# A change to a kernel

A Trainium2 kernel in raw Bass. Each change is traced through the code before it is run; then its result is given, and at the end why.

## The inputs

From the reference program:

~~~python
kernel_name = 'mk_lm_tower_d1_tok_ids256_r4_a9478b'
~~~

The reference program's inputs, by name, type and shape:

~~~text
x: int32 [128, 128]
L0_tok_emb_table: float32 [25001, 64]
L0_tok_geo_table: float32 [25001, 64]
L0_tok_visit_table: float32 [25001, 24]
L0_tok_w_item: float32 [64, 64]
L0_tok_b_item: float32 [64]
L0_tok_w_geo: float32 [64, 64]
L0_tok_b_geo: float32 [64]
L0_tok_w_visit: float32 [24, 64]
L0_tok_b_visit: float32 [64]
L0_tok_w_fuse: float32 [192, 64]
L0_tok_b_fuse: float32 [64]
L0_tok_ln_gamma: float32 [64]
L0_tok_ln_beta: float32 [64]
L0_attn_Wq: float32 [64, 64]
L0_attn_bq: float32 [64]
L0_attn_Wk: float32 [64, 64]
L0_attn_bk: float32 [64]
L0_attn_Wv: float32 [64, 64]
L0_attn_bv: float32 [64]
L0_attn_Wo: float32 [64, 64]
L0_attn_bo: float32 [64]
L0_ffn_attention_mask: float32 [8, 1, 1, 1024]
L0_ffn_wr: float32 [64, 1]
L0_ffn_br: float32 [1]
L0_ffn_w1: float32 [64, 256]
L0_ffn_b1: float32 [256]
L0_ffn_w2: float32 [256, 64]
L0_ffn_b2: float32 [64]
~~~

## The kernel

This version passes the check below. Parts that the changes do not touch are left out, as marked.

~~~python
from contextlib import ExitStack
import concourse.bass as bass
from concourse import mybir
F32 = mybir.dt.float32
F32R = mybir.dt.float32r
BF16 = mybir.dt.bfloat16
I32 = mybir.dt.int32
ALU = mybir.AluOpType
ACT = mybir.ActivationFunctionType
AX = mybir.AxisListType.X
P = 128
D = 64
VD = 24
FEAT = 2 * D + VD
HEADS = 4
HD = D // HEADS
VC = 32
HID = 4 * D
GB = 4
NG = P // GB
GT = GB * P
ROW = P // HEADS
KEEP = P // 2 - 1
LN_EPS = 1e-5
SCALE = HD ** -0.5
LOWEST = -3.0e38
FIRST = 4
TAIL = P - GB * 4
PARTS = ((0, TAIL), (TAIL, P))
DVE_SUMS = ((0, 16), (16, 8), (24, 8), (32, 8), (40, 8), (48, 8), (TAIL, 8), (P - GB, GB))
POOL_SUMS = ((56, 8), (64, 8), (72, 8), (80, 8), (88, 8), (96, 8), (104, 8), (TAIL + 8, 4))
ACT_SCALES = (1, 2, 3)
STORES = "PPPDDPPPPDDDDPDD"
_COLS = [
# ... lines 35 to 44 left out
PACKED = _at
def build(nc, ids, table, packed, out):
    with ExitStack() as ctx:
        def sb(name, shape, dt=F32):
            return ctx.enter_context(nc.sbuf_tensor(name, shape, dt))
        def sem(name):
            return ctx.enter_context(nc.semaphore(name))
        wt = sb("wt", [P, PACKED])
        w = {n: wt[:, a:b] for n, (a, b) in COL.items()}
        wo_part = sb("wo_part", [P, 3, D], BF16)
        wo_rest = sb("wo_rest", [P, 2, D])
        ident = w["ident"]
        ident_bf = sb("ident_bf", [P, P], BF16)
        ones = sb("ones", [P, P])
        g_tenth = sb("g_tenth", [P, D])
        b_tenth = sb("b_tenth", [P, D])
        ids_sb = sb("ids_sb", [P, P], I32)
        idx_all = sb("idx_all", [P, P], I32)
        valid = sb("valid", [P, P])
        R = sb("R", [P, P, D])
        Y = sb("Y", [P, P, D])
        W = sb("W", [P, P])
        idx = [sb(f"idx{p}", [P, GB], I32) for p in range(2)]
        G = [sb(f"G{p}", [P, GB, FEAT]) for p in range(2)]
        gv = sb("gv", [P, GB, VD])
        ig_in = sb("ig_in", [P, GT])
        vi_in = sb("vi_in", [P, P])
        cat = sb("cat", [P, GT])
        catv = sb("catv", [P, 2 * P])
        fused = sb("fused", [P, 2 * P])
        st1, st2, st3 = (sb(f"st{n}", [P, GB, 6]) for n in (1, 2, 3))
        mv1, mv2, mv3 = (sb(f"mv{n}", [P, GB, 2]) for n in (1, 2, 3))
        ve1, ve2, ve3 = (sb(f"ve{n}", [P, GB]) for n in (1, 2, 3))
        rs1, rs2, rs3 = (sb(f"rs{n}", [P, GB]) for n in (1, 2, 3))
        rm1 = sb("rm1", [P, GB])
        minus_half = sb("minus_half", [P, GB])
        c1 = sb("c1", [P, GB, D])
        t1 = sb("t1", [P, GB, D])
        s1 = sb("s1", [P, GB, D])
        u = sb("u", [P, GB, D])
        u0 = sb("u0", [P, GB, D])
        c2 = sb("c2", [P, GB, D])
        x2 = sb("x2", [P, GB, D])
        x2t = sb("x2t", [P, 2 * P])
        q_s = [sb(f"q_s{p}", [P, GT]) for p in range(2)]
        k_s = [sb(f"k_s{p}", [P, GT]) for p in range(2)]
        V = [sb(f"V{p}", [P, GB, HEADS, VC]) for p in range(2)]
        neg_max = sb("neg_max", [P, P])
        max_t = sb("max_t", [GB * HEADS, P])
        prob = sb("prob", [P, GB, HEADS, P])
        pv_t = sb("pv_t", [P, GT])
        rsum = sb("rsum", [P, GB, HEADS])
        o = sb("o", [P, GB, P], BF16)
        o_t = sb("o_t", [P, GT], BF16)
        c3 = sb("c3", [P, GB, D])
        x3 = sb("x3", [P, GB, D])
        x3t = sb("x3t", [P, 2 * P])
        xw = sb("xw", [P, GB, D])
        hid = sb("hid", [P, 2, GT])
        table_for = sb("table_for", [1, 2])
        wt_rank = sb("wt_rank", [P, P])
        left = sb("left", [P, P])
        top = sb("top", [P, 8])
        over = sb("over", [P, P])
        equal = sb("equal", [P, P])
        order = sb("order", [P, P])
        room = sb("room", [P, 1])
        coef_t = sb("coef_t", [P, P])
        coef = sb("coef", [P, P])
        psum = ctx.enter_context(nc.psum_tensor("psum", [P, 8, 512], F32))
        bank = [psum[:, n, :] for n in range(8)]
        ids_in = sem("ids_in")
        consts_in = sem("consts_in")
        consts_ready = sem("consts_ready")
        zeros_ready = sem("zeros_ready")
        ids_ready = sem("ids_ready")
        gathered = [sem(f"gathered{p}") for p in range(2)]
        S = {n: sem(n) for n in (
            "idx_ready", "gv_ready", "gt_ready", "vt_ready", "gt_out", "vt_out", "ig_ready",
            "vi_ready",
            "cat_ready", "catv_ready", "fu_ready", "fused_ready", "ft_ready",
            "st1_ready", "mv1_ready", "ve1_ready", "rs1_ready", "rm1_ready", "c1_ready", "t1_ready", "s1_ready", "c2_ready", "c3_ready",
            "u0_ready", "u_ready", "h1_ready", "st2_ready", "mv2_ready",
            "ve2_ready", "rs2_ready", "x2_ready",
            "xt_ready", "x2t_ready", "q_ready", "k_ready", "v_ready",
# ... lines 130 to 135 left out
        )}
        wT_ready, vector_step, coefT_ready, cT_ready, coef_ready = (
            sem(n) for n in ("wT_ready", "vector_step", "coefT_ready", "cT_ready", "coef_ready"))
        scaled, summed, pool_scaled, pool_summed = (
            sem(n) for n in ("scaled", "summed", "pool_scaled", "pool_summed"))
        act_scaled = sem("act_scaled")
        stored = sem("stored")
        passed = sem("passed")
        def wait(eng, name, per, g, k=None, alone=False):
            k = per if k is None else k
            if type(g) is int:
                if g < 0:
                    return
                if g >= NG:
                    g, k = NG - 1, per
            eng.wait_ge(S[name], g * per + k)
            if alone and type(g) is not int:
                eng.sem_inc(passed, 1)
        def ends(eng, name, per, g, k=None, alone=False):
            if type(g) is int:
                wait(eng, name, per, g, k, alone)
        def on(g):
            return type(g) is not int or 0 <= g < NG
        def of(tile, g):
            return tile[:, bass.ds(g * GB, GB)]
        def pipeline(eng, step, ahead=2):
            turns = (NG - ahead - FIRST) // 2
            for i in range(-2, FIRST):
                step(i, i % 2, i // 2)
            with eng.Fori(0, turns) as t:
                for odd in range(2):
                    step(t * 2 + (FIRST + odd), odd, t + FIRST // 2)
            for i in range(FIRST + 2 * turns, NG - 2):
                step(i, i % 2, i // 2)
        def late(i):
            return type(i) is int and i >= NG
        def ffn_bank(d):
            return 1 if late(d + 1) else 6
        Q_BANKS, K_BANKS = (3, 4), (1, 2)
        def two_banks(banks, part=0):
            first, last = banks
            return psum[:, first:last + 1, part * 2 * P:(part + 1) * 2 * P]
        def by_row(tile):
            return tile.rearrange("p (r n) -> p r n", r=2)
        def slot(s):
            at = s % 2 * 2 + s // 2
            return slice(at * P, (at + 1) * P), at
        def wo_bank(e):
            return bank[3] if late(e + 1) else bank[6]
        block = ctx.enter_context(nc.Block())
        @block.sync
        def _(sp):
            sp.dma_start(ids_sb[:, :], ids).then_inc(ids_in, 16)
            sp.dma_start(wt[:, :], packed).then_inc(consts_in, 16)
            sp.wait_ge(zeros_ready, 3)
            def step(i, odd, half):
                c = i
                if on(c):
                    wait(sp, "max_t_ready", 1, c)
                    sp.dma_start(q_s[odd][HD:P:ROW, :].rearrange("h (b q) -> h b q", b=GB),
                                 max_t[:, :]).then_inc(S["max_row_in"], 16)
            pipeline(sp, step)
            step(NG - 2, 0, NG // 2 - 1)
            step(NG - 1, 1, NG // 2 - 1)
            def store(first, count):
                sp.dma_start(out[first:first + count, :, :].rearrange("b t d -> t b d"),
                             R[:, first:first + count, :]).then_inc(stored, 16)
            n_dve = n_pool = 0
            for who in STORES:
                if who == "D":
                    sp.wait_ge(summed, n_dve + 1)
                    store(*DVE_SUMS[n_dve])
                    n_dve += 1
                else:
                    sp.wait_ge(pool_summed, n_pool + 1)
                    store(*POOL_SUMS[n_pool])
                    n_pool += 1
            sp.wait_ge(stored, 16 * len(STORES))
        @block.gpsimd
        def _(pool):
            def fetch(g, par):
                wait(pool, "idx_ready", 1, g, alone=True)
                wait(pool, "gt_ready", 1, g - 2, alone=True)
                wait(pool, "gv_ready", 1, g - 2, alone=True)
                wait(pool, "u_ready", 1, g - 2, alone=True)
                for b in range(GB):
                    pool.indirect_dma_start(
                        G[par][:, b, :], None, table,
                        bass.IndirectOffsetOnAxis(ap=idx[par][:, b:b + 1], axis=0),
                    ).then_inc(gathered[par], 16)
            def rstd(ve, rs, src, dst, g):
                wait(pool, src, 1, g, alone=True)
                pool.tensor_tensor(rs[:, :], ve[:, :], minus_half[:, :], ALU.pow
                                   ).then_inc(S[dst], 1)
            def base(g, par):
                wait(pool, "h1_ready", 1, g - 1, alone=True)
                pool.tensor_tensor(
                    u0[:, :, :], of(valid, g).unsqueeze(2).to_broadcast([P, GB, D]),
                    b_tenth[:, :].unsqueeze(1).to_broadcast([P, GB, D]), ALU.mult
                ).then_inc(S["u0_ready"], 1)
                wait(pool, "u0_ready", 1, g, alone=True)
                pool.tensor_tensor(u[:, :, :], u0[:, :, :], G[par][:, :, 0:D], ALU.add
                                   ).then_inc(S["u_ready"], 1)
            def visit(g, par, g_half):
                pool.wait_ge(gathered[par], g_half * 64 + 64)
                wait(pool, "vt_ready", 1, g - 1, alone=True)
                pool.tensor_copy(gv[:, :, :], G[par][:, :, 2 * D:FEAT]).then_inc(S["gv_ready"], 1)
            pool.wait_ge(ids_ready, 2)
            fetch(0, 0)
            pool.memset(minus_half[:, :], -0.5)
            pool.memset(neg_max[:, :], 0.0)
            pool.memset(o[:, :, :], 0.0).then_inc(zeros_ready, 1)
            pool.wait_ge(zeros_ready, 1)
            pool.memset(o[:, :, D:D + 1], 1.0).then_inc(zeros_ready, 1)
            for p in range(2):
                pool.memset(V[p][:, :, :, HD + 1:VC], 0.0)
                last = pool.memset(V[p][:, :, :, HD:HD + 1], 1.0)
            last.then_inc(zeros_ready, 1)
            visit(0, 0, 0)
            pool.wait_ge(consts_ready, 1)
            base(0, 0)
            def add_routed(n):
                first, count = POOL_SUMS[n]
                part = slice(first, first + count)
                pool.tensor_tensor(Y[:, part, :], Y[:, part, :],
                                   coef[:, part].unsqueeze(2).to_broadcast([P, count, D]),
                                   ALU.mult).then_inc(pool_scaled, 1)
                pool.wait_ge(pool_scaled, n + 1)
                pool.tensor_tensor(R[:, part, :], R[:, part, :], Y[:, part, :], ALU.add
                                   ).then_inc(pool_summed, 1)
            def weighted(d):
                wait(pool, "x3_ready", 1, d, alone=True)
                wait(pool, "w_ready", 1, d - 1, alone=True)
                pool.tensor_tensor(xw[:, :, :], x3[:, :, :],
                                   w["wr"].unsqueeze(1).to_broadcast([P, GB, D]), ALU.mult
                                   ).then_inc(S["xw_ready"], 1)
            def add_x3(d):
                wait(pool, "x3_ready", 1, d, alone=True)
                pool.tensor_tensor(of(R, d), of(R, d), x3[:, :, :], ALU.add
                                   ).then_inc(S["r_ready"], 1)
            def step(i, odd, half):
                a, d, nxt = i + 2, i - 2, i + 3
                if on(d):
                    rstd(ve3, rs3, "ve3_ready", "rs3_ready", d)
                if on(nxt):
                    fetch(nxt, 1 - odd)
                if on(a):
                    rstd(ve1, rs1, "ve1_ready", "rs1_ready", a)
                if on(nxt):
                    visit(nxt, 1 - odd, half + 1 + odd)
                if on(d):
                    weighted(d)
                if on(d):
                    add_x3(d)
                if on(nxt):
                    base(nxt, 1 - odd)
                if on(a):
                    rstd(ve2, rs2, "ve2_ready", "rs2_ready", a)
            pipeline(pool, step, ahead=3)
            rstd(ve3, rs3, "ve3_ready", "rs3_ready", NG - 4)
            weighted(NG - 4)
            add_x3(NG - 4)
            rstd(ve3, rs3, "ve3_ready", "rs3_ready", NG - 3)
            weighted(NG - 3)
            add_x3(NG - 3)
            pool.wait_ge(coef_ready, 1)
            wait(pool, "y_ready", 1, TAIL // GB - 1)
            add_routed(0)
            rstd(ve3, rs3, "ve3_ready", "rs3_ready", NG - 2)
            weighted(NG - 2)
            add_x3(NG - 2)
            add_routed(1)
            add_routed(2)
            rstd(ve3, rs3, "ve3_ready", "rs3_ready", NG - 1)
            weighted(NG - 1)
            add_x3(NG - 1)
            add_routed(3)
            add_routed(4)
            add_routed(5)
            add_routed(6)
            pool.wait_ge(coef_ready, 2)
            wait(pool, "y_ready", 1, NG - 2)
            add_routed(7)
        @block.scalar
        def _(act):
            def scale_routed(n):
                act.wait_ge(coef_ready, 1)
                wait(act, "y_ready", 1, TAIL // GB - 1)
                first, count = DVE_SUMS[n]
                for q in range(first, first + count):
                    last = act.activation(Y[:, q, :], Y[:, q, :], ACT.Copy, scale=coef[:, q:q + 1])
                last.then_inc(act_scaled, 1)
            act.wait_ge(consts_ready, 1)
            act.wait_ge(zeros_ready, 3)
            def exponentials(c, h):
                ends(act, "pv_ready", 1, c - 1)
                wait(act, "st_ready", HEADS, c, h + 1)
                act.activation(prob[:, :, h, :], bank[h].rearrange("p (b q) -> p b q", b=GB),
                               ACT.Exp, scale=SCALE).then_inc(S["prob_ready"], 1)
            def hidden(d, m):
                ends(act, "f2_ready", 1, d - 1)
                wait(act, "f1_ready", 4, d)
                act.activation(by_row(hid[:, m, :]), two_banks((ffn_bank(d), ffn_bank(d) + 1), m),
                               ACT.Gelu_apprx_tanh, bias=w["b_1"][:, m:m + 1]
                               ).then_inc(S["hid_ready"], 1)
            def gathered_out(a):
                wait(act, "gt_ready", 1, a)
                act.activation(ig_in[:, :], bank[4][:, :], ACT.Copy).then_inc(S["gt_out"], 1)
            def visits_out(a):
                wait(act, "vt_ready", 1, a)
                act.activation(vi_in[0:GB * VD, :], bank[5][0:GB * VD, 0:P], ACT.Copy
                               ).then_inc(S["vt_out"], 1)
            def item_geo(a):
                wait(act, "ig_ready", 1, a)
                act.activation(cat[:, :], bank[6][:, :], ACT.Gelu, bias=w["b_ig"]
                               ).then_inc(S["cat_ready"], 1)
            def visit(a):
                wait(act, "vi_ready", 1, a)
                act.activation(catv[:, :], bank[7][:, 0:2 * P], ACT.Gelu, bias=w["b_vi"]
                               ).then_inc(S["catv_ready"], 1)
            def values_out(e):
                wait(act, "pv_ready", 1, e)
                act.activation(pv_t[:, :], bank[5][:, :], ACT.Copy
                               ).then_inc(S["pvt_out"], 1)
            def x2_out(b):
                wait(act, "xt_ready", 1, b)
                ends(act, "v_ready", 1, b - 1)
                act.activation(x2t[:, :], bank[4][:, 0:2 * P], ACT.Copy).then_inc(S["x2t_ready"], 1)
            def fuse(a):
                wait(act, "fu_ready", 1, a)
                ends(act, "ft_ready", 1, a - 1)
                act.activation(fused[:, :], bank[6][:, 0:2 * P], ACT.Gelu, bias=w["b_fu"]
                               ).then_inc(S["fused_ready"], 1)
            def maxima_out(c):
                wait(act, "mt_ready", 1, c)
                ends(act, "max_row_in", 16, c - 1)
                act.activation(max_t[:, :], bank[0][0:GB * HEADS, 0:P], ACT.Copy
                               ).then_inc(S["max_t_ready"], 1)
            def x3_out(d):
                wait(act, "x3t_ready", 1, d)
                act.activation(x3t[:, :], bank[ffn_bank(d) + 1][:, 0:2 * P], ACT.Copy
                               ).then_inc(S["x3t_out"], 1)
            def load_for_ffn():
                act.activation(table_for[0:1, 0:1], ident[0:1, 0:1], ACT.Gelu_apprx_tanh)
            def queries_out(b, odd):
                wait(act, "q_ready", 2, b)
                ends(act, "st_ready", HEADS, b - 2)
                act.activation(by_row(q_s[1 - odd][:, :]), two_banks(Q_BANKS),
                               ACT.Identity, bias=w["b_q"]).then_inc(S["qs_ready"], 1)
            def load_for_exp():
                act.activation(table_for[0:1, 1:2], ident[0:1, 0:1], ACT.Exp)
            def step(i, odd, half):
                a, b, c, e, d = i + 2, i + 1, i, i - 1, i - 2
                if on(e):
                    exponentials(e, 2)
                if on(e):
                    exponentials(e, 3)
                if on(e):
                    exponentials(e, 0)
                if on(e):
                    exponentials(e, 1)
                if on(a):
                    gathered_out(a)
                if on(a):
                    visits_out(a)
                if on(a):
                    item_geo(a)
                if on(a):
                    visit(a)
                if on(e):
                    values_out(e)
                if on(b):
                    x2_out(b)
                if on(a):
                    fuse(a)
                if on(c):
                    maxima_out(c)
                if on(d):
                    x3_out(d)
                if on(d):
                    load_for_ffn()
                if on(b):
                    queries_out(b, odd)
                if on(d):
                    hidden(d, 0)
                if on(d):
                    hidden(d, 1)
            pipeline(act, step)
            exponentials(NG - 3, 2)
            exponentials(NG - 3, 3)
            exponentials(NG - 3, 0)
            exponentials(NG - 3, 1)
            values_out(NG - 3)
            x2_out(NG - 1)
            maxima_out(NG - 2)
            x3_out(NG - 4)
            load_for_ffn()
            queries_out(NG - 1, 0)
            hidden(NG - 4, 0)
            hidden(NG - 4, 1)
            exponentials(NG - 2, 2)
            exponentials(NG - 2, 3)
            exponentials(NG - 2, 0)
            exponentials(NG - 2, 1)
            x3_out(NG - 3)
            values_out(NG - 2)
            load_for_ffn()
            maxima_out(NG - 1)
            hidden(NG - 3, 0)
            hidden(NG - 3, 1)
            load_for_exp()
            exponentials(NG - 1, 0)
            exponentials(NG - 1, 1)
            exponentials(NG - 1, 2)
            exponentials(NG - 1, 3)
            values_out(NG - 1)
            x3_out(NG - 2)
            load_for_ffn()
            hidden(NG - 2, 0)
            hidden(NG - 2, 1)
            scale_routed(1)
            x3_out(NG - 1)
            scale_routed(2)
            hidden(NG - 1, 0)
            hidden(NG - 1, 1)
            scale_routed(3)
        @block.vector
        def _(dve):
            dve.wait_ge(ids_in, 16)
            dve.tensor_scalar(idx_all[:, :], ids_sb[:, :], 0, 25000, ALU.max, ALU.min
                              ).then_inc(ids_ready, 1)
            dve.tensor_scalar(valid[:, :], ids_sb[:, :], 0, None, ALU.not_equal
                              ).then_inc(ids_ready, 1)
            dve.wait_ge(ids_ready, 2)
            dve.tensor_copy(idx[0][:, :], of(idx_all, 0)).then_inc(S["idx_ready"], 1)
            dve.memset(ones[:, :], 1.0)
            dve.wait_ge(consts_in, 16)
            dve.tensor_copy(wo_part[:, 0, :], w["w_o"])
            dve.tensor_copy(ident_bf[:, :], ident)
            dve.tensor_scalar(g_tenth[:, :], w["gamma"], 0.1, None, ALU.mult)
            dve.tensor_scalar(b_tenth[:, :], w["beta"], 0.1, None, ALU.mult
                              ).then_inc(vector_step, 1)
            dve.wait_ge(vector_step, 1)
            dve.tensor_tensor(wo_rest[:, 0, :], w["w_o"], wo_part[:, 0, :], ALU.subtract
                              ).then_inc(vector_step, 1)
            dve.wait_ge(vector_step, 2)
            dve.tensor_copy(wo_part[:, 1, :], wo_rest[:, 0, :]).then_inc(vector_step, 1)
            dve.wait_ge(vector_step, 3)
            dve.tensor_tensor(wo_rest[:, 1, :], wo_rest[:, 0, :], wo_part[:, 1, :], ALU.subtract
                              ).then_inc(vector_step, 1)
            dve.wait_ge(vector_step, 4)
            dve.tensor_copy(wo_part[:, 2, :], wo_rest[:, 1, :]).then_inc(consts_ready, 1)
            setup_steps = 4
            dve.wait_ge(consts_ready, 1)
            dve.wait_ge(zeros_ready, 3)
            def stats(src, st, done, g):
                for b in range(GB):
                    last = dve.bn_stats(st[:, b, :], src(b))
                last.then_inc(S[done], 1)
            def means(st, mv, st_done, mv_done, g):
                wait(dve, st_done, 1, g, alone=True)
                for b in range(GB):
                    last = dve.bn_aggr(mv[:, b, :], st[:, b, :])
                last.then_inc(S[mv_done], 1)
            def variances(mv, ve, mv_done, ve_done, g):
                wait(dve, mv_done, 1, g)
                dve.tensor_scalar(ve[:, :], mv[:, :, 1], LN_EPS, None, ALU.add
                                  ).then_inc(S[ve_done], 1)
            def over_features(column):
                return column.unsqueeze(2).to_broadcast([P, GB, D])
            def center(dst, src, mv, done, g):
                wait(dve, "mv" + done[1:], 1, g)
                dve.tensor_tensor(dst[:, :, :], src, over_features(mv[:, :, 0]), ALU.subtract
                                  ).then_inc(S[done], 1)
            def scale(dst, src, rs, done):
                dve.tensor_tensor(dst[:, :, :], src[:, :, :], over_features(rs[:, :]), ALU.mult
                                  ).then_inc(S[done], 1)
            def kept(g):
                return lambda s: R[:, bass.ds(g * GB + s, 1), :].rearrange("p b d -> p (b d)")
            ft = bank[5][:, 0:GB * D].rearrange("p (b d) -> p b d", b=GB)
            n = [setup_steps]
            def done(ins):
                n[0] += 1
                ins.then_inc(vector_step, 1)
                dve.wait_ge(vector_step, n[0])
            def take_weights(part):
                rows = slice(0, PARTS[part][1] - PARTS[part][0])
                dve.wait_ge(wT_ready, part + 1)
                done(dve.tensor_scalar(wt_rank[rows, :], bank[4 * (1 - part)][rows, 0:P],
                                       w["br"][rows, :], None, ALU.add))
            def rounds(part, r0, r1):
                rows = slice(0, PARTS[part][1] - PARTS[part][0])
                for r in range(r0, r1):
                    src = left if r else wt_rank
                    done(dve.max(top[rows, :], src[rows, :]))
                    done(dve.match_replace(left[rows, :], top[rows, :], src[rows, :], LOWEST))
            def select(part):
# ... lines 533 to 536 left out
                done(dve.tensor_scalar(equal[rows, :], wt_rank[rows, :], least, None,
                                       ALU.is_equal))
                dve.tensor_reduce(room[rows, :], over[rows, :], AX, ALU.add, negate=True)
                done(dve.tensor_tensor_scan(order[rows, :], ones[rows, :],
                                            equal[rows, :], 0.0, ALU.mult, ALU.add))
                done(dve.tensor_scalar(room[rows, :], room[rows, :], float(KEEP), None, ALU.add))
                done(dve.scalar_tensor_tensor(order[rows, :], order[rows, :], room[rows, :],
                                              equal[rows, :], ALU.is_le, ALU.mult))
                done(dve.tensor_tensor(order[rows, :], order[rows, :], over[rows, :], ALU.add))
                dve.tensor_tensor(coef_t[rows, :], order[rows, :], wt_rank[rows, :], ALU.mult
                                  ).then_inc(coefT_ready, 1)
            def take_coef(part):
                dve.wait_ge(cT_ready, part + 1)
                first, end = PARTS[part]
                dve.tensor_copy(coef[:, first:end], bank[4][:, 0:end - first]
                                ).then_inc(coef_ready, 1)
                dve.wait_ge(coef_ready, part + 1)
            def add_routed(n):
                first, count = DVE_SUMS[n]
                part = slice(first, first + count)
                if n in ACT_SCALES:
                    dve.wait_ge(act_scaled, ACT_SCALES.index(n) + 1)
                else:
                    dve.tensor_tensor(Y[:, part, :], Y[:, part, :],
                                      coef[:, part].unsqueeze(2).to_broadcast([P, count, D]),
                                      ALU.mult).then_inc(scaled, 1)
                    dve.wait_ge(scaled, n + 1 - sum(m < n for m in ACT_SCALES))
                dve.tensor_tensor(R[:, part, :], R[:, part, :], Y[:, part, :], ALU.add
                                  ).then_inc(summed, 1)
            def ffn_out(d):
                wait(dve, "f2_ready", 1, d)
                dve.tensor_tensor(
                    of(Y, d), bank[ffn_bank(d) + 1][:, 0:GB * D].rearrange("p (b d) -> p b d", b=GB),
                    w["b2"].unsqueeze(1).to_broadcast([P, GB, D]), ALU.add
                ).then_inc(S["y_ready"], 1)
            def residual(d):
                wait(dve, "wo_ready", 1, d)
                dve.tensor_tensor(of(R, d), of(R, d),
                                  wo_bank(d)[:, 0:GB * D].rearrange("p (b d) -> p b d", b=GB),
                                  ALU.add).then_inc(S["h2_ready"], 1)
            def maxima(c, heads):
                for h in heads:
                    wait(dve, "s_ready", HEADS, c, h + 1)
                    dve.tensor_reduce(neg_max[:, GB * h:GB * h + GB],
                                      bank[h].rearrange("p (b k) -> p b k", b=GB),
                                      AX, ALU.max, negate=True).then_inc(S["max_ready"], 1)
            pv = bank[5][:, :].rearrange("p (b h d) -> p b h d", b=GB, h=HEADS)
            def next_indices(n, odd):
                dve.tensor_copy(idx[1 - odd][:, :], of(idx_all, n)
                                ).then_inc(S["idx_ready"], 1)
            def norm2(b):
                wait(dve, "rs2_ready", 1, b)
                ends(dve, "xt_ready", 1, b - 1)
                wait(dve, "c2_ready", 1, b)
                scale(x2, c2, rs2, "x2_ready")
            def norm3(d):
                wait(dve, "rs3_ready", 1, d)
                ends(dve, "r_ready", 1, d - 1)
                ends(dve, "x3t_ready", 1, d - 1)
                wait(dve, "c3_ready", 1, d)
                scale(x3, c3, rs3, "x3_ready")
            def sums(e):
                wait(dve, "pb_ready", 1, e)
                dve.reciprocal(rsum[:, :, :], pv[:, :, :, HD]).then_inc(S["rsum_ready"], 1)
            def divide(e):
                wait(dve, "rsum_ready", 1, e)
                ends(dve, "ot_ready", 1, e - 1)
                dve.tensor_tensor(
                    o[:, :, 0:D].rearrange("p b (h d) -> p b h d", h=HEADS), pv[:, :, :, 0:HD],
                    rsum[:, :, :].unsqueeze(3).to_broadcast([P, GB, HEADS, HD]), ALU.mult
                ).then_inc(S["o_ready"], 1)
            def keys_out(b, odd):
                wait(dve, "k_ready", 2, b)
                ends(dve, "st_ready", HEADS, b - 2)
                dve.tensor_scalar(by_row(k_s[1 - odd][:, :]), two_banks(K_BANKS), w["b_k"],
                                  None, ALU.add).then_inc(S["ks_ready"], 1)
            def attention_out(e):
                wait(dve, "ot_ready", 1, e)
                dve.tensor_copy(o_t[:, :], bank[0][:, 0:2 * P].bitcast(BF16)
                                ).then_inc(S["o_t_ready"], 1)
            def with_gamma(a):
                wait(dve, "c1_ready", 1, a)
                dve.tensor_tensor(t1[:, :, :], c1[:, :, :],
                                  g_tenth[:, :].unsqueeze(1).to_broadcast([P, GB, D]), ALU.mult
                                  ).then_inc(S["t1_ready"], 1)
            def v_out(b, odd):
                wait(dve, "v_ready", 1, b)
                ends(dve, "pv_ready", 1, b - 2)
                dve.tensor_tensor(
                    V[1 - odd][:, :, :, 0:HD],
                    bank[4][:, 0:GB * D].rearrange("p (b h d) -> p b h d", b=GB, h=HEADS),
                    w["bv"].rearrange("p (h d) -> p h d", h=HEADS).unsqueeze(1).to_broadcast(
                        [P, GB, HEADS, HD]), ALU.add).then_inc(S["v_out"], 1)
            def masked(a):
                wait(dve, "t1_ready", 1, a, alone=True)
                ends(dve, "u_ready", 1, a)
                wait(dve, "rs1_ready", 1, a, alone=True)
                dve.tensor_tensor(rm1[:, :], rs1[:, :], of(valid, a), ALU.mult
                                  ).then_inc(S["rm1_ready"], 1)
            def norm1(a):
                wait(dve, "rm1_ready", 1, a, alone=True)
                scale(s1, t1, rm1, "s1_ready")
            def rows(a):
                wait(dve, "s1_ready", 1, a)
                dve.tensor_tensor(of(R, a), s1[:, :, :], u[:, :, :], ALU.add
                                  ).then_inc(S["h1_ready"], 1)
            def sums3(e):
                wait(dve, "h2_ready", 1, e, alone=True)
                stats(kept(e), st3, "st3_ready", e)
            def route(d):
                wait(dve, "xw_ready", 1, d)
                dve.tensor_reduce(of(W, d), xw[:, :, :], AX, ALU.add
                                  ).then_inc(S["w_ready"], 1)
            def step(i, odd, half):
                a, b, c, e, d = i + 2, i + 1, i, i - 1, i - 2
                if on(i + 3):
                    next_indices(i + 3, odd)
                if on(d):
                    center(c3, of(R, d), mv3, "c3_ready", d)
                if on(b):
                    norm2(b)
                if on(d):
                    norm3(d)
                if on(c):
                    maxima(c, (1,))
                if on(e):
                    sums(e)
                if on(e):
                    divide(e)
                if on(b):
                    keys_out(b, odd)
                if on(e):
                    attention_out(e)
                if on(a):
                    wait(dve, "ft_ready", 1, a, alone=True)
                    stats(lambda s: ft[:, s, :], st1, "st1_ready", a)
                if on(a):
                    means(st1, mv1, "st1_ready", "mv1_ready", a)
                if on(a):
                    variances(mv1, ve1, "mv1_ready", "ve1_ready", a)
                if on(a):
                    center(c1, ft, mv1, "c1_ready", a)
                if on(a):
                    with_gamma(a)
                if on(b):
                    v_out(b, odd)
                if on(a):
                    masked(a)
                if on(a):
                    norm1(a)
                if on(e):
                    residual(e)
                if on(a):
                    rows(a)
                if on(e):
                    sums3(e)
                if on(a):
                    wait(dve, "h1_ready", 1, a, alone=True)
                    stats(kept(a), st2, "st2_ready", a)
                if on(e):
                    means(st3, mv3, "st3_ready", "mv3_ready", e)
                if on(a):
                    means(st2, mv2, "st2_ready", "mv2_ready", a)
                if on(d):
                    ffn_out(d)
                if on(a):
                    variances(mv2, ve2, "mv2_ready", "ve2_ready", a)
                if on(e):
                    variances(mv3, ve3, "mv3_ready", "ve3_ready", e)
                if on(b):
                    maxima(b, (0,))
                if on(b):
                    maxima(b, (2,))
                if on(a):
                    center(c2, of(R, a), mv2, "c2_ready", a)
                if on(b):
                    maxima(b, (3,))
                if on(d):
                    route(d)
            pipeline(dve, step, ahead=3)
            take_weights(0)
            center(c3, of(R, NG - 4), mv3, "c3_ready", NG - 4)
            norm2(NG - 1)
            norm3(NG - 4)
            maxima(NG - 2, (1,))
            sums(NG - 3)
            divide(NG - 3)
            keys_out(NG - 1, 0)
            attention_out(NG - 3)
            rounds(0, 0, 4)
            v_out(NG - 1, 0)
            residual(NG - 3)
            sums3(NG - 3)
            means(st3, mv3, "st3_ready", "mv3_ready", NG - 3)
            ffn_out(NG - 4)
            variances(mv3, ve3, "mv3_ready", "ve3_ready", NG - 3)
            center(c3, of(R, NG - 3), mv3, "c3_ready", NG - 3)
            route(NG - 4)
            rounds(0, 4, 6)
            norm3(NG - 3)
            maxima(NG - 1, (0, 1, 2, 3))
            sums(NG - 2)
            divide(NG - 2)
            attention_out(NG - 2)
            rounds(0, 6, KEEP // 8)
            select(0)
            residual(NG - 2)
            sums3(NG - 2)
            means(st3, mv3, "st3_ready", "mv3_ready", NG - 2)
            variances(mv3, ve3, "mv3_ready", "ve3_ready", NG - 2)
            center(c3, of(R, NG - 2), mv3, "c3_ready", NG - 2)
            ffn_out(NG - 3)
            route(NG - 3)
            take_coef(0)
            norm3(NG - 2)
            sums(NG - 1)
# ... lines 753 to 758 left out
            variances(mv3, ve3, "mv3_ready", "ve3_ready", NG - 1)
            center(c3, of(R, NG - 1), mv3, "c3_ready", NG - 1)
            wait(dve, "r_ready", 1, TAIL // GB - 1)
            add_routed(0)
# ... lines 763 to 780 left out
        def _(pe):
            pe.wait_ge(consts_ready, 1)
            pe.wait_ge(zeros_ready, 3)
            mm = nc.tensor.matmul
            def attention_t(e):
                wait(pe, "o_ready", 1, e)
                wait(pe, "max_t_ready", 1, e + 1)
                for s in range(GB):
                    last = mm(bank[0][:, s * D:(s + 1) * D].bitcast(BF16),
                              o[:, s, :], ident_bf[:, :], start=True, stop=True,
                              is_transpose=True)
                last.then_inc(S["ot_ready"], 1)
# ... lines 793 to 804 left out
            def ffn_second(d):
                wait(pe, "hid_ready", 2, d)
                for s in range(GB):
                    for m in range(2):
                        last = mm(bank[ffn_bank(d) + 1][:, s * D:(s + 1) * D],
                                  hid[:, m, slot(s)[0]], w["w_2"][:, m * D:(m + 1) * D],
                                  start=(m == 0), stop=(m == 1))
                last.then_inc(S["f2_ready"], 1)
            def weights_t(part):
                first, end = PARTS[part]
                wait(pe, "w_ready", 1, end // GB - 1)
                wait(pe, "v_out", 1, NG - 2 + part)
                mm(bank[4 * (1 - part)][0:end - first, 0:P], W[:, first:end], ident,
                   start=True, stop=True, is_transpose=True).then_inc(wT_ready, 1)
            def coefficients(part):
                rows = slice(0, PARTS[part][1] - PARTS[part][0])
                pe.wait_ge(coefT_ready, part + 1)
                mm(bank[4][:, rows], coef_t[rows, :], ident[rows, rows],
                   start=True, stop=True, is_transpose=True).then_inc(cT_ready, 1)
            def values(odd):
                for s in range(GB):
                    for h in range(HEADS):
                        last = mm(bank[5][h * VC:(h + 1) * VC, s * P:(s + 1) * P],
                                  V[1 - odd][:, s, h, :], prob[:, slot(s)[1], h, :],
                                  start=True, stop=True, tile_position=(0, h * VC))
                last.then_inc(S["pv_ready"], 1)
            def values_back(e):
                wait(pe, "pvt_out", 1, e)
                for s in range(GB):
                    last = mm(bank[5][:, s * P:(s + 1) * P], pv_t[:, s * P:(s + 1) * P], ident,
                              start=True, stop=True, is_transpose=True)
                last.then_inc(S["pb_ready"], 1)
            def scores_t(odd, at):
                tok = slice(at * P, (at + 1) * P)
                for h in range(HEADS):
                    rows = slice(ROW * h, ROW * h + ROW)
                    last = mm(bank[h][:, tok], k_s[odd][rows, tok], q_s[odd][rows, tok],
                              start=True, stop=True, tile_position=(ROW * h, 0))
                    if at == GB - 1:
                        last.then_inc(S["st_ready"], 1)
            def gathered_t(a, odd, half):
                pe.wait_ge(gathered[odd], (half + 1) * 64 + 64)
                wait(pe, "v_out", 1, a - 2)
                for s in range(GB):
                    last = mm(bank[4][:, s * P:(s + 1) * P], G[odd][:, s, 0:2 * D], ident,
                              start=True, stop=True, is_transpose=True)
                last.then_inc(S["gt_ready"], 1)
            def visits_t(a):
                wait(pe, "gv_ready", 1, a)
                wait(pe, "c1_ready", 1, a - 1)
                mm(bank[5][0:GB * VD, 0:P], gv[:, :, :].rearrange("p b d -> p (b d)"), ident,
                   start=True, stop=True, is_transpose=True).then_inc(S["vt_ready"], 1)
            def scores(c, odd):
                wait(pe, "ks_ready", 1, c)
# ... lines 859 to 868 left out
            def item_geo(a):
                wait(pe, "gt_out", 1, a)
                wait(pe, "h2_ready", 1, a - 4)
                mm(bank[6][:, :], w["w_ig"], ig_in[:, :], start=True, stop=True
                   ).then_inc(S["ig_ready"], 1)
            def visit(a):
                wait(pe, "vt_out", 1, a)
                wait(pe, "y_ready", 1, a - 5)
                for n in range(2):
                    last = mm(bank[7][:, n * P:(n + 1) * P],
                              w["w_vi"][0:GB * VD, n * P:(n + 1) * P], vi_in[0:GB * VD, :],
                              start=True, stop=True)
                last.then_inc(S["vi_ready"], 1)
            def values_of(e, odd):
                ends(pe, "prob_ready", GB, e)
                ends(pe, "v_out", 1, e)
                wait(pe, "vt_out", 1, e + 3)
                values(odd)
# ... lines 887 to 895 left out
            def x2_t(b):
                wait(pe, "x2_ready", 1, b)
                ends(pe, "gt_out", 1, b + 1)
                for j in range(2):
                    last = mm(bank[4][:, j * P:(j + 1) * P],
                              x2[:, 2 * j:2 * j + 2, :].rearrange("p r d -> p (r d)"),
                              ident, start=True, stop=True, is_transpose=True)
                last.then_inc(S["xt_ready"], 1)
# ... lines 904 to 911 left out
            def maxima_t(c):
                wait(pe, "max_ready", GB, c)
                mm(bank[0][:, 0:P], neg_max[:, :], ident, start=True, stop=True,
                   is_transpose=True).then_inc(S["mt_ready"], 1)
            def queries(b):
# ... lines 917 to 923 left out
            def keys(b):
                ends(pe, "max_ready", GB, b - 1)
                for r in range(2):
                    rows = slice(r * D, r * D + D)
                    mm(bank[K_BANKS[r]][:, 0:2 * P], w["w_k"][rows, :], x2t[rows, :],
                       start=True, stop=True, tile_position=(r * D, 0)
                       ).then_inc(S["k_ready"], 1)
            def fused_t(a):
                wait(pe, "fused_ready", 1, a)
                wait(pe, "o_ready", 1, a - 3)
                for n in range(2):
                    last = mm(bank[5][:, n * P:(n + 1) * P], fused[:, n * P:(n + 1) * P],
                              ident, start=True, stop=True, is_transpose=True)
                last.then_inc(S["ft_ready"], 1)
# ... lines 938 to 947 left out
            def scores_back(c, odd):
                wait(pe, "max_row_in", 16, c)
                wait(pe, "o_t_ready", 1, c - 1)
                wait(pe, "qs_ready", 1, c + 1)
                wait(pe, "ks_ready", 1, c + 1)
                for at in range(GB):
                    scores_t(odd, at)
            def v_product(b):
                wait(pe, "qs_ready", 1, b)
                for j in range(2):
                    last = mm(bank[4][:, j * P:(j + 1) * P], x2t[:, j * P:(j + 1) * P],
                              w["w_v"], start=True, stop=True)
                last.then_inc(S["v_ready"], 1)
            def step(i, odd, half):
                a, b, c, e, d = i + 2, i + 1, i, i - 1, i - 2
                if on(a):
                    gathered_t(a, odd, half)
                if on(a):
                    visits_t(a)
                if on(c):
                    scores(c, odd)
                if on(a):
                    item_geo(a)
                if on(a):
                    visit(a)
                if on(e):
                    values_of(e, odd)
                if on(a):
                    fuse(a)
                if on(b):
                    x2_t(b)
                if on(e):
                    values_back(e)
                if on(d):
                    x3_t(d)
                if on(c):
                    maxima_t(c)
                if on(b):
                    queries(b)
                if on(b):
                    keys(b)
                if on(e):
                    attention_t(e)
                if on(a):
                    fused_t(a)
                if on(d):
                    ffn_first(d)
                if on(c):
                    scores_back(c, odd)
                if on(b):
                    v_product(b)
                if on(e):
                    project(e)
                if on(d):
                    ffn_second(d)
            pipeline(pe, step)
            scores(NG - 2, 0)
            weights_t(0)
# ... lines 1006 to 1041 left out
def kernel(x, L0_tok_emb_table, L0_tok_geo_table, L0_tok_visit_table, L0_tok_w_item,
# ... lines 1043 to 1051 left out
    def per_head(wt):
        wide = np.zeros((wt.shape[0], HEADS, ROW), np.float32)
        wide[:, :, :HD] = wt.reshape(wt.shape[0], HEADS, HD)
        return wide.reshape(wt.shape[0], P)
    for n, src in (("w_q", L0_attn_Wq), ("w_k", L0_attn_Wk)):
        c[n][:D] = c[n][D:] = per_head(np.asarray(src).T)
# ... lines 1058 to 1078 left out
    c["b_1"][:, 0], c["b_1"][:, 1] = np.asarray(L0_ffn_b1)[:P], np.asarray(L0_ffn_b1)[P:]
    c["b_k"][HD::ROW] = 1.0
    arrays = {
        "ids": np.ascontiguousarray(np.asarray(x).T),
# ... lines 1083 to 1087 left out
    args = [nc.dram_tensor(n, a.shape, mybir.dt.from_np(a.dtype), kind="ExternalInput").ap()
            for n, a in arrays.items()]
    out = nc.dram_tensor("out", (P, P, D), F32, kind="ExternalOutput").ap()
    build(nc, *args, out)
    r = run_bass_kernel_spmd(nc, [arrays], core_ids=[0])
    return r.results[0]["out"]
~~~

## The check

Each version is built for the chip and then run in the instruction-level simulator with its race detector on. The run must end, and the outputs must be finite and agree with the reference within bounds. A version can fail by a data race, a semaphore race, a deadlock, NaN or inf, wrong values, a read of memory that it has not written, or a refusal by the build. The simulator fills memory that was never written with NaN and refuses most reads of bytes that still belong to an earlier tile.

## Change 1, to the kernel above

~~~diff
--- before.py
+++ after.py
@@ -81,8 +81,8 @@
         c1 = sb("c1", [P, GB, D])
         t1 = sb("t1", [P, GB, D])
         s1 = sb("s1", [P, GB, D])
-        u = sb("u", [P, GB, D])
-        u0 = sb("u0", [P, GB, D])
+        u = [sb(f"u{p}", [P, GB, D]) for p in range(2)]
+        u_base = sb("u_base", [P, GB, D])
         c2 = sb("c2", [P, GB, D])
         x2 = sb("x2", [P, GB, D])
         x2t = sb("x2t", [P, 2 * P])
@@ -169,6 +169,8 @@
                 step(i, i % 2, i // 2)
         def late(i):
             return type(i) is int and i >= NG
+        def filling(i):
+            return type(i) is int and i < 0
         def ffn_bank(d):
             return 1 if late(d + 1) else 6
         Q_BANKS, K_BANKS = (3, 4), (1, 2)
@@ -228,13 +230,13 @@
                 pool.tensor_tensor(rs[:, :], ve[:, :], minus_half[:, :], ALU.pow
                                    ).then_inc(S[dst], 1)
             def base(g, par):
-                wait(pool, "h1_ready", 1, g - 1, alone=True)
+                wait(pool, "h1_ready", 1, g - 2, alone=True)
                 pool.tensor_tensor(
-                    u0[:, :, :], of(valid, g).unsqueeze(2).to_broadcast([P, GB, D]),
+                    u_base[:, :, :], of(valid, g).unsqueeze(2).to_broadcast([P, GB, D]),
                     b_tenth[:, :].unsqueeze(1).to_broadcast([P, GB, D]), ALU.mult
                 ).then_inc(S["u0_ready"], 1)
                 wait(pool, "u0_ready", 1, g, alone=True)
-                pool.tensor_tensor(u[:, :, :], u0[:, :, :], G[par][:, :, 0:D], ALU.add
+                pool.tensor_tensor(u[par][:, :, :], u_base[:, :, :], G[par][:, :, 0:D], ALU.add
                                    ).then_inc(S["u_ready"], 1)
             def visit(g, par, g_half):
                 pool.wait_ge(gathered[par], g_half * 64 + 64)
@@ -254,6 +256,7 @@
             visit(0, 0, 0)
             pool.wait_ge(consts_ready, 1)
             base(0, 0)
+            fetch(1, 1)
             def add_routed(n):
                 first, count = POOL_SUMS[n]
                 part = slice(first, first + count)
@@ -274,24 +277,26 @@
                 pool.tensor_tensor(of(R, d), of(R, d), x3[:, :, :], ALU.add
                                    ).then_inc(S["r_ready"], 1)
             def step(i, odd, half):
-                a, d, nxt = i + 2, i - 2, i + 3
+                a, d, nxt, far = i + 2, i - 2, i + 3, i + 4
                 if on(d):
                     rstd(ve3, rs3, "ve3_ready", "rs3_ready", d)
-                if on(nxt):
-                    fetch(nxt, 1 - odd)
+                if on(d):
+                    weighted(d)
+                if on(d):
+                    add_x3(d)
+                if on(nxt) and not filling(i):
+                    visit(nxt, 1 - odd, half + 1 + odd)
+                    base(nxt, 1 - odd)
                 if on(a):
                     rstd(ve1, rs1, "ve1_ready", "rs1_ready", a)
-                if on(nxt):
+                if on(far):
+                    fetch(far, odd)
+                if on(nxt) and filling(i):
                     visit(nxt, 1 - odd, half + 1 + odd)
-                if on(d):
-                    weighted(d)
-                if on(d):
-                    add_x3(d)
-                if on(nxt):
                     base(nxt, 1 - odd)
                 if on(a):
                     rstd(ve2, rs2, "ve2_ready", "rs2_ready", a)
-            pipeline(pool, step, ahead=3)
+            pipeline(pool, step, ahead=4)
             rstd(ve3, rs3, "ve3_ready", "rs3_ready", NG - 4)
             weighted(NG - 4)
             add_x3(NG - 4)
@@ -467,7 +472,8 @@
             dve.tensor_scalar(valid[:, :], ids_sb[:, :], 0, None, ALU.not_equal
                               ).then_inc(ids_ready, 1)
             dve.wait_ge(ids_ready, 2)
-            dve.tensor_copy(idx[0][:, :], of(idx_all, 0)).then_inc(S["idx_ready"], 1)
+            for p in range(2):
+                dve.tensor_copy(idx[p][:, :], of(idx_all, p)).then_inc(S["idx_ready"], 1)
             dve.memset(ones[:, :], 1.0)
             dve.wait_ge(consts_in, 16)
             dve.tensor_copy(wo_part[:, 0, :], w["w_o"])
@@ -636,9 +642,9 @@
             def norm1(a):
                 wait(dve, "rm1_ready", 1, a, alone=True)
                 scale(s1, t1, rm1, "s1_ready")
-            def rows(a):
+            def rows(a, odd):
                 wait(dve, "s1_ready", 1, a)
-                dve.tensor_tensor(of(R, a), s1[:, :, :], u[:, :, :], ALU.add
+                dve.tensor_tensor(of(R, a), s1[:, :, :], u[odd][:, :, :], ALU.add
                                   ).then_inc(S["h1_ready"], 1)
             def sums3(e):
                 wait(dve, "h2_ready", 1, e, alone=True)
@@ -649,8 +655,8 @@
                                   ).then_inc(S["w_ready"], 1)
             def step(i, odd, half):
                 a, b, c, e, d = i + 2, i + 1, i, i - 1, i - 2
-                if on(i + 3):
-                    next_indices(i + 3, odd)
+                if on(i + 4):
+                    next_indices(i + 4, 1 - odd)
                 if on(d):
                     center(c3, of(R, d), mv3, "c3_ready", d)
                 if on(b):
@@ -687,7 +693,7 @@
                 if on(e):
                     residual(e)
                 if on(a):
-                    rows(a)
+                    rows(a, odd)
                 if on(e):
                     sums3(e)
                 if on(a):
@@ -713,7 +719,7 @@
                     maxima(b, (3,))
                 if on(d):
                     route(d)
-            pipeline(dve, step, ahead=3)
+            pipeline(dve, step, ahead=4)
             take_weights(0)
             center(c3, of(R, NG - 4), mv3, "c3_ready", NG - 4)
             norm2(NG - 1)
~~~

### Trace

1. The hunks in diff order.
 - Buffers: `u` becomes `u[0]`, `u[1]`; `u0` becomes `u_base`.
 - `filling(i)` is new: true for integer i below 0.
 - `base`: the `h1_ready` wait moves from g-1 to g-2; it writes `u_base` and `u[par]`.
 - Pool prologue: `fetch(1, 1)` is added, touching `idx[1]`, `G[1]` and `gathered[1]`.
 - Pool `step`: `weighted`/`add_x3` move up, `visit`/`base` precede `rstd(ve1...)` except when filling, the fetch is for i+4, and `ahead=4`.
 - Vector prologue: both `idx` buffers are filled.
 - `rows` takes `odd` and reads `u[odd]`; `next_indices(i + 4, 1 - odd)`; `ahead=4`.

2. Loop bounds. NG is 32 and FIRST is 4. With ahead=3, turns = 25//2 = 12; with ahead=4, turns = 24//2 = 12. Both give dynamic i of 4..27 and static 28, 29. In the dynamic part far reaches 31, in range. At i=28, nxt=31 is on and far=32 is off; at i=29 both are off. Fetches are 0 and 1 in the prologue, then 2..31 at i=-2..27, each once. Index copies are 0, 1, then 2..31, so `idx_ready` ends at 32.

3. Parity. far=i+4 has parity `odd`, and `fetch(far, odd)` uses `idx[odd]`. `next_indices(i + 4, 1 - odd)` writes `idx[1-(1-odd)]`, which is `idx[odd]`. `base(nxt, 1 - odd)` writes `u[1-odd]` for i+3; `rows(a, odd)` reads `u[odd]` for i+2. All agree. For i=-2 `visit(1, 1, 0)` waits for 64 on `gathered[1]`; for i=4, half=2, group 7 waits 3*64+64=256, the fourth odd group.

4. Can `gathered` be incremented ahead of a waiter with a lower threshold? `fetch(g)` waits `gt_ready` and `gv_ready` for g-2. `gathered_t(g-2)` and `visit(g-2)` have therefore passed their waits on that semaphore, and four copies of 16 give exactly 64 per group. In the prologue, `fetch(1)` is the first user of `gathered[1]`.

5. Is `G` overwritten early? Its readers are `gathered_t`, `visit` and the add in `base`. `fetch` waits `gt_ready`, `gv_ready` and `u_ready` of g-2, covering all three. The add reads `G[par]` after the full-count wait in `visit`, which still precedes it.

6. `u` hazards. `base(g)` writes `u[par]`, last read by `rows(g-2)`, and `wait(pool, "h1_ready", 1, g - 2...)` covers that. For the read, `masked` has `ends(dve, "u_ready", 1, a)` on static trips only. On dynamic trips it waits `rs1_ready` of a=i+2. Pool issues that pow in step i, while `base(i+2)` ran in step i-1. GpSimd runs its queue in FIFO order on each core's own partitions, and completion of the pow joins all cores, so `u` is ready.

7. `u_base` is single and the old wait on `h1_ready` g-1 is gone. Could mult(g) overwrite it before add(g-1) reads it? While filling, `fetch(2)` waits `u_ready` of 0 before `base(1)`, and `fetch(3)` waits `u_ready` of 1 before `base(2)`. For `base(3)` at i=0 no explicit wait names `u_ready` of 2. Both instructions are Pool instructions on the same partitions, with the pow for `rs2` and the `gv` copy between them. The Trainium skill's GPSIMD engine reference says a core starts its share of the next instruction after finishing its own share of the previous, and the hazard it describes is across cores. The mult and add use identical partition ranges, so for `base(3)` only the per-core order is left. The read of `u_base` by the add has its `u0_ready` wait.

8. Deadlock in a middle trip, i=10. Pool wants `ve3_ready` of 8 (Vector step 9), then `x3_ready` of 8, early in Vector step 10. Vector reaches it through `norm2(11)`, needing `rs2_ready` of 11 from the end of Pool step 9, and `rs3_ready` of 8, just issued. Then `visit(13)` needs `vt_ready` of 12. PE step 10 reaches that through group 12's gather, `v_out` of 10, `gv_ready` of 12 from Pool step 9, and `c1_ready` of 11 from Vector step 9. `base(13)` needs `h1_ready` of 11, from Vector step 9. The pow needs `ve1_ready` of 12, not dependent on anything later in Pool step 10. `fetch(14)` needs `gt_ready` of 12, early in PE step 10. No cycle appears.

9. Deadlock while filling and at the end. At i=-2 the pow needs `ve1_ready` of 0, fed by `visit(0)` and `fetch(0)`. `fetch(2)` needs `idx_ready` 3, the first act of Vector step -2. `visit(1)` needs `gathered[1]` at 64 and `vt_ready` of 0. All are met. At i=28 `visit(31)` has its gather from step 27, and the drain code after the loop is unchanged.

10. Is `idx` overwritten while a gather still uses it? In Vector step i, group i+4 replaces group i+2. For i of at least 1, Pool step i-1 ran `visit(i+2)`, with its full `gathered` wait, before the pow giving `rs1_ready` of i+1. Vector waited for that in `masked(i+1)`.

11. The filling trips differ. At i=-2 Vector overwrites `idx[0]`, used by `fetch(0)`, having waited only `zeros_ready` 3 on the Pool side. At i=-1 it overwrites `idx[1]`, used by `fetch(1)`, after `rs1_ready` of 0. At i=0 it replaces group 2's indices in `idx[0]` after `rs1_ready` of 1, a pow issued after `fetch(2)` but before `visit(2)`. None proves the gather has landed. The question is who reads the offsets. The Trainium skill's page on DMA says Q7 cores compute the descriptors for a DMA issued from GpSimd, so offsets are consumed there, before data moves. The memsets and both pows sit behind the fetches on Pool's queue and use all cores, so their completion follows descriptor generation. This closes on queue order rather than on `gathered`. A detector that charges the offset read to the transfer until completion would report a race here.

12. Moves within Pool's step. `rs1`, `rs2` and `rs3` are still rewritten behind `ve` waits that follow Vector's last read. `xw` keeps its `w_ready` wait, `gv` keeps `vt_ready` of g-1, and `add_x3` still precedes the next trip's pow that releases `norm3`. Space grows by one [P, 4, 64] fp32 tile, 1 KiB per partition; the printed tiles leave wide room, though PACKED is not shown. Operand kinds are unchanged.

13. Weighing. Counts, parities and waits agree on all trips, and no cycle was found. The riskiest new access is the early rewrite of `idx` in filling steps, closed by `last.then_inc(zeros_ready, 1)` and the `rs1_ready` pows behind the fetches on Pool's queue. The next is the `u_base` reuse, left to per-core order. The forecast is a pass, with a data race on `idx` as the main alternative.

Verdict before the run: it passes the check (chance of passing: 64 in 100).

### Result

The version failed with a data race.

~~~text
RaceCondition: Single-core race (core 0)
WRITE(idx0) without proper synchronization with prior op READ(idx0) that updates gathered0 to 16, but this WRITE only waited on gathered0 >= 0.
Prior Instruction I-123 :  PL DMACopy out=[dt.float32@G0_set:[[608, 128], [1, 152]]] in=[dt.float32@table_set:[[152, 25001], [1, 152]], dt.int32@idx0_set:[[4, 128], [1, 1]], R[Pool_last_index_121]] queue=qPoolDynamic mode=Copy oob_is_err=True cce_op=AluOpType.bypass single_packet=False ant_dge_precooked=False  update:S[gathered0]+=16
Current Instruction I-1005 : DVE TensorCopy wait:S[zeros_ready]>=3 out=[dt.int32@idx0_set:[[4, 128], [1, 4]]] in=[dt.int32@idx_all_set+8:[[128, 128], [1, 4]]]  update:S[idx_ready]++1
~~~

## Trying a fix

Step 11 found it: I-1005, filling trip -2's `next_indices`, rewrites `idx0` while I-123, `fetch(0)`, is charged its offset read until `gathered0` counts. `gv_ready` of n-2 must precede each static rewrite. `base(3)` likewise rests on queue order; `u_ready` of g-1 supplies it.

~~~diff
--- before.py
+++ after.py
@@ -232,4 +232,5 @@
             def base(g, par):
                 wait(pool, "h1_ready", 1, g - 2, alone=True)
+                ends(pool, "u_ready", 1, g - 1)
                 pool.tensor_tensor(
                     u_base[:, :, :], of(valid, g).unsqueeze(2).to_broadcast([P, GB, D]),
@@ -589,4 +590,5 @@
             pv = bank[5][:, :].rearrange("p (b h d) -> p b h d", b=GB, h=HEADS)
             def next_indices(n, odd):
+                ends(dve, "gv_ready", 1, n - 2)
                 dve.tensor_copy(idx[1 - odd][:, :], of(idx_all, n)
                                 ).then_inc(S["idx_ready"], 1)
~~~

`visit` copies `gv` only after all four gathers of its group, so `gv_ready` orders the rewrite in trips -2, -1 and 0; later trips already had `rs1_ready`. The new waits ask for `visit(0)`, `visit(1)` and `visit(2)`, none of which needs the Vector step that waits, and `u_ready` asks for an earlier Pool instruction. No count changes. A hidden second fault, perhaps in left-out lines, is the remaining risk; a pass is likely. Chance of passing: 84 in 100.

The patched version passed the check.

The run confirms that the patched version passes the check; it was not run on a chip. The `gv_ready` wait cures the reported race. "must precede each static rewrite" is too strong: at i=1 to 3 the `rs1_ready` wait of the trip before already orders the rewrite. There the added waits ask for `visit(3)` to `visit(5)`, which the try's list of visits leaves out. The `u_ready` hunk was not tested alone, so its need is not proven.

## Why change 1 failed

The rule comes from the message: a read by a gather stays open past a later memset on Pool's queue; waiting for its completion count, directly or through an instruction behind such a wait, closes it. The DMA page of the Trainium skill agrees that the completion semaphore is the ordering an author has. Before the change, the i=-2 copy wrote `idx[1]`, then unread; `idx[0]` waited until after `masked(0)`, whose `rs1_ready` pow followed `visit(0, 0, 0)`. Harm on a chip is unclear.

The trace in hindsight. Step 11 went wrong. It found the exact pair and even wrote that a detector charging "the offset read to the transfer until completion would report a race here", then closed it on queue order. Step 13 repeats that closing. A later Pool memset does not stand for the gather's own completion signal, `.then_inc(gathered[par], 16)`.

The i=-1 rewrite of `idx[1]` is likely a second race of the same kind (not run). The pow behind `rs1_ready` of 0 precedes `visit(1, 1, 0)`; the patched version waits there too.

Step 11 was too gloomy about i=0. At i=-1 Vector's `maxima(b, (0,))` with b=0 waits for `s_ready`, likely raised by `scores(0)`, whose body is left out and which PE issues after `gathered_t` has waited for 128. The patch's wait at i=0 is then likely redundant.

Step 7 left the reuse of `u_base` to per-core order, and no run shows that wrong. The patched version adds `ends(pool, "u_ready", 1, g - 1)`, so its static trips do not rely on that order.

To carry over. When a prefetch is moved further ahead, check that each rewrite of a gather's offset buffer, the filling steps above all, follows a wait that implies the gather's full completion count. A later compute instruction on the issuing queue shows this to the checker only when it stands behind such a wait or an explicit drain.
